# A change to a kernel

A Trainium2 kernel in raw Bass. Each change is traced through the code before it is run; then its result is given, and at the end why.

## The inputs

From the reference program:

~~~python
kernel_name = 'mk_xattn_ffn_d2_seqx_r4_843b65'
~~~

The reference program's inputs, by name, type and shape:

~~~text
x: float32 [2, 512, 256]
ctx_1024: float32 [2, 1024, 256]
fside_Bx16xSxS2_0: float32 [2, 16, 512, 1024]
fside_SxS2_0: float32 [512, 1024]
mask_1x1xSxS2_bk1: bool [1, 1, 512, 1024]
mask_BxS2_bf0: bool [2, 1024]
L0_xattn_Wq: float32 [256, 256]
L0_xattn_bq: float32 [256]
L0_xattn_Wk: float32 [256, 256]
L0_xattn_bk: float32 [256]
L0_xattn_Wv: float32 [256, 256]
L0_xattn_bv: float32 [256]
L0_xattn_Wo: float32 [256, 256]
L0_xattn_bo: float32 [256]
L0_ffn_router_w: float32 [256, 8]
L0_ffn_w0_kernel: float32 [8, 256, 1368]
L0_ffn_w1_kernel: float32 [8, 256, 1368]
L0_ffn_wo_kernel: float32 [8, 1368, 256]
L1_xattn_Wq: float32 [256, 256]
L1_xattn_bq: float32 [256]
L1_xattn_Wk: float32 [256, 256]
L1_xattn_bk: float32 [256]
L1_xattn_Wv: float32 [256, 256]
L1_xattn_bv: float32 [256]
L1_xattn_Wo: float32 [256, 256]
L1_xattn_bo: float32 [256]
L1_ffn_conf_w: float32 [8, 256]
L1_ffn_conf_b: float32 [8]
L1_ffn_gate_w: float32 [8, 1024, 256]
L1_ffn_up_w: float32 [8, 1024, 256]
L1_ffn_down_w: float32 [8, 256, 1024]
L1_ffn_wealth: float32 [8]
~~~

## The kernel

This version passes the check below. Parts that the changes do not touch are left out, as marked.

~~~python
from contextlib import ExitStack, contextmanager
import concourse.bass as bass
from concourse import mybir
F32 = mybir.dt.float32
BF16 = mybir.dt.bfloat16
U8 = mybir.dt.uint8
U32 = mybir.dt.uint32
I32 = mybir.dt.int32
ALU = mybir.AluOpType
ACT = mybir.ActivationFunctionType
AX = mybir.AxisListType
P = 128
# ... lines 13 to 16 left out
DT = D // P
# ... lines 18 to 22 left out
E1, I1 = 8, 1024
TILES = 2 * TOK // P + E1 - 1
# ... lines 25 to 276 left out
def k_stack(pr, sp, l, i, b):
    for r in range(6):
        sp.dma_start(pr.K[b][r * DH:(r + 1) * DH, bass.ds(i % 2, 1)].rearrange("d o h k -> d (o h) k"),
                     pr.t["k_scr"][l, K_PARTS[r], bass.ds(i * (HG * DH), HG * DH), b * SK:(b + 1) * SK]
                     .rearrange("(h d) k -> d h k", h=HG)).then_inc(pr.load[l][b], 16)
def q_stack(pr, sp, l, i, b):
    for r in range(6):
        sp.dma_start(pr.Q[b][r * DH:(r + 1) * DH, bass.ds(i % 2, 1)].rearrange("d o h k -> d (o h) k"),
                     pr.t["q_scr"][l, Q_PARTS[r], bass.ds(i * (HG * DH), HG * DH), b * SQ:(b + 1) * SQ]
# ... lines 286 to 403 left out
def attend(pr, l, m):
    nc, t = pr.nc, pr.t
    with pr.stage() as c:
# ... lines 407 to 441 left out
        with nc.Block() as block:
# ... lines 443 to 473 left out
            def _(pool):
                nc.gpsimd.memset(mpart[:], 1.0).then_inc(init, 1)
                def values(u, i, b):
                    pool.wait_ge(evac_done, u + 1)
                    passed(pool, pool_step)
                    nc.gpsimd.tensor_copy(V[b][:, :, :, 0:DH],
                                          m.vals[:, b * KT:(b + 1) * KT, bass.ds(i * (HG * DH), HG * DH)]
# ... lines 481 to 501 left out
                def cut_mask(kt):
                    x = cols[:, bass.ds(kt, 1)].rearrange("p o q -> p (o q)")
                    part = [cparts[:, k, bass.ds(kt, 1)].rearrange("p o q -> p (o q)") for k in range(3)]
# ... lines 505 to 522 left out
                def unit(i, b, has_next):
                    if has_next:
# ... lines 525 to 537 left out
            def _(pe):
                pe.sem_inc(pv_done, 2)
                def stack(X, rows, k, h, cols):
                    return X[0:rows, bass.ds(k, 1), h, cols].rearrange("r o c -> r (o c)")
# ... lines 542 to 553 left out
                def col_scores(u, i, b, kt, hp):
                    n = u * 16 + kt * 2 + hp
                    slot = hp
                    pe.wait_ge(exp_done, n + 1)
                    for e in range(2):
                        h = 2 * hp + e
                        mm = pe.matmul(st_ps[:, 2 * slot + e], stack(K[b], ROWS, i % 2, h, slice(kt * P, (kt + 1) * P)),
                                       stack(Q[b], ROWS, i % 2, h, slice(0, SQ)),
                                       start=True, stop=False)
                        if l == 0:
                            mm = pe.matmul(st_ps[:, 2 * slot + e], pr.ident_bf[:], m.bias_hi[:, kt], start=False, stop=True)
                        else:
                            for j in range(4):
                                mm = pe.matmul(st_ps[32 * j:32 * j + 32, 2 * slot + e], pr.ident3[:],
# ... lines 568 to 584 left out
                def unit(i, b, has_next):
                    u = i * 2 + b
                    un, nb = nxt(i, b)
                    for kt in range(KT):
                        jobs = list(a_jobs(kt)) if has_next else []
                        if kt == 0 and has_next:
# ... lines 591 to 602 left out
                        if kt == TURN_AT and has_next:
                            turn_max(un, nb, 0)
                    if has_next:
# ... lines 606 to 611 left out
            def _(act):
# ... lines 613 to 615 left out
                def max_row(u, i, b, c2):
                    act.wait_ge(mt_done, u * 2 + c2 + 1)
                    nc.scalar.activation(Q[b][STACK:ROWS, bass.ds(i % 2, 1), 2 * c2:2 * c2 + 2].rearrange("p o h q -> p (o h q)"),
# ... lines 619 to 621 left out
                def unit(i, b, has_next):
                    u = i * 2 + b
                    un, nb = nxt(i, b)
                    for kt in range(KT):
# ... lines 626 to 631 left out
                        if kt == TURN_AT and has_next:
                            max_row(un, i + b, nb, 0)
                    if has_next:
                        max_row(un, i + b, nb, 1)
                    act.wait_ge(pv_done, u * 8 + KT + 2)
                    nc.scalar.activation(m.out[:, bass.ds(i, 1), b], o_ps[:, 0], ACT.Copy).then_inc(evac_done, 1)
                units(act, unit)
            @block.vector
            def _(dve):
# ... lines 641 to 658 left out
                def unit(i, b, has_next):
                    u = i * 2 + b
                    un, nb = nxt(i, b)
                    for kt in range(KT):
                        if has_next:
# ... lines 664 to 767 left out
def moe_capacity(pr):
# ... lines 769 to 771 left out
    with pr.stage() as c:
# ... lines 773 to 862 left out
                    def link(ins):
                        count[0] += 1
                        ins.then_inc(g_step, 1)
                        dve.wait_ge(g_step, count[0])
# ... lines 867 to 926 left out
        with nc.Block() as block:
# ... lines 928 to 945 left out
            def _(pe):
                with pe.Fori(0, E0 // 2) as i:
                    for s in range(2):
                        e = i * 2 + s
                        pe.wait_ge(w_in[s], i * 64 + 64)
                        for j, (h0, hn) in enumerate(HJ):
                            if j >= 4:
                                pe.wait_ge(hid_done, e * NJ + j - 3)
                            for w, off in ((w0[s], 0), (w1[s], 256)):
                                for k in range(DT):
                                    mm = pe.matmul(h_ps[0:hn, j % 4, off:off + 256], w[:, k, h0:h0 + hn],
                                                   ein[:, k, bass.ds(e, 1)],
# ... lines 958 to 987 left out
            def _(dve):
                nc.vector.memset(eout[:, :, :, 0:1], 0.0).then_inc(e_copied, 2)
                with dve.Fori(0, E0 // 2) as i:
                    for s in range(2):
# ... lines 992 to 997 left out
                        nc.vector.tensor_copy(eout[:, bass.ds(e, 1)].rearrange("p o r m -> p (o r m)"),
# ... lines 999 to 1003 left out
def moe_top2(pr):
    nc, t = pr.nc, pr.t
    with pr.stage() as c:
        wg = pr.sb(c, "wg", [P, 2, DT, I1], F32)
# ... lines 1008 to 1012 left out
        table = pr.sb(c, "tile_table", [P, 2 * TILES + E1], I32)
        w_in = [pr.sem(f"w1_in{s}") for s in range(2)]
        def load_weights(sp, e, s):
            sp.dma_start(wg[:, s], t["gateT"][e].rearrange("(t p) i -> p t i", p=P)).then_inc(w_in[s], 16)
            sp.dma_start(wu[:, s], t["upT"][e].rearrange("(t p) i -> p t i", p=P)).then_inc(w_in[s], 16)
            sp.dma_start(wd[:, s], t["downT"][e].rearrange("(t p) d -> p t d", p=P)).then_inc(w_in[s], 16)
        with pr.stage() as c1:
            norm = NormSteps(pr, c1, "fn1")
            cw = pr.sb(c1, "conf_w", [P, DT, E1], F32)
            cb = pr.sb(c1, "conf_b", [P, E1], F32)
            wealth = pr.sb(c1, "wealth", [P, E1], F32)
            g3 = lambda name: pr.sb(c1, name, [P, NT, E1], F32)
            g2 = lambda name: pr.sb(c1, name, [P, NT], F32)
            g1 = lambda name: pr.sb(c1, name, [P, E1], F32)
# ... lines 1027 to 1031 left out
            count, tiles, end, start = g1("count"), g1("tiles"), g1("end"), g1("start")
# ... lines 1033 to 1047 left out
            with nc.Block() as block:
# ... lines 1049 to 1053 left out
                    load_weights(sp, 0, 0)
                    load_weights(sp, 1, 1)
                    sp.wait_ge(norm.s_y, NT)
                    sp.dma_start(t["y_scr"].rearrange("(t p) d -> p t d", p=P), pr.y[:]).then_inc(y_out, 16)
                    sp.wait_ge(y_out, 16)
                @block.gpsimd
                def _(pool):
                    g = nc.gpsimd
                    loose = dict(allow_small_or_imprecise_dtypes=True)
                    g.iota(steps[:], pattern=[[P, 8]], base=0, channel_multiplier=0, **loose).then_inc(iota_done, 1)
                    g.iota(line[:], pattern=[[1, P]], base=0, channel_multiplier=0, **loose).then_inc(iota_done, 1)
                    g.iota(token[:], pattern=[[P, NT]], base=0, channel_multiplier=1, **loose).then_inc(iota_done, 1)
                    norm.pool(pool)
                @block.tensor
                def _(pe):
                    norm.tensor(pe, tps)
                    pe.wait_ge(c_in, 48)
                    pe.wait_ge(norm.s_yT, NT // 2)
                    for g in range(NT):
                        for k in range(DT):
                            mm = pe.matmul(rps[:, 0, g * E1:(g + 1) * E1], pr.yT[:, k, g * P:(g + 1) * P], cw[:, k],
                                           start=(k == 0), stop=(k == DT - 1))
                    mm.then_inc(l_ready, 1)
                    pe.wait_ge(c_done, 1)
                    flat = chosen[:].rearrange("p g e -> p (g e)")
                    pe.matmul(rps[:, 1, 0:NT * E1], pr.lower[:], flat, start=True, stop=True)
                    pe.matmul(rps[:, 2, 0:NT * E1], pr.ones[:], flat, start=True, stop=True).then_inc(r_ready, 1)
                    pe.wait_ge(hot_done, 1)
                    for n in range(2 * NT):
                        mm = pe.matmul(ips[:, 0, 0:TILES], hot_row[:, n], hot_tile[:, n],
                                       start=(n == 0), stop=(n == 2 * NT - 1))
                    mm.then_inc(i_ready, 1)
                @block.scalar
                def _(act):
                    norm.scalar(act, tps)
                    act.wait_ge(z_done, 1)
                    nc.scalar.activation(bids[:], bids[:], ACT.Sigmoid).then_inc(sig_done, 1)
                    act.wait_ge(diff_done, 1)
                    nc.scalar.activation(low[:], low[:], ACT.Exp).then_inc(exp_done, 1)
                @block.vector
                def _(dve):
                    v = nc.vector
                    n_links = [0]
                    def link(ins):
                        n_links[0] += 1
                        ins.then_inc(b_step, 1)
                        dve.wait_ge(b_step, n_links[0])
                    wide = lambda a: a.unsqueeze(2).broadcast_to([P, NT, E1])
                    by_e = lambda a: a.unsqueeze(1).broadcast_to([P, NT, E1])
                    def best(src, value, one_hot):
                        link(v.tensor_reduce(value[:], src[:], AX.X, ALU.max))
                        link(v.tensor_tensor(tmp[:], src[:], wide(value[:]), ALU.is_equal))
                        link(v.tensor_tensor(tmp[:], tmp[:], by_e(pr.desc[:]), ALU.mult))
                        link(v.tensor_reduce(low[:], tmp[:], AX.X, ALU.max))
                        link(v.tensor_tensor(one_hot[:], by_e(pr.desc[:]), wide(low[:]), ALU.is_equal))
                    norm.vector(dve)
                    dve.wait_ge(l_ready, 1)
                    v.tensor_tensor(bids[:], rps[:, 0, 0:NT * E1].rearrange("p (g e) -> p g e", g=NT), by_e(cb[:]),
                                    ALU.add).then_inc(z_done, 1)
                    dve.wait_ge(sig_done, 1)
                    link(v.tensor_tensor(bids[:], bids[:], by_e(wealth[:]), ALU.mult))
                    best(bids, top[0], one[0])
                    link(v.tensor_scalar(tmp[:], one[0][:], -1.0, 1.0, ALU.mult, ALU.add))
                    link(v.tensor_tensor(rest[:], bids[:], tmp[:], ALU.mult))
                    link(v.scalar_tensor_tensor(out=rest[:], in0=one[0][:], scalar=-BIG, in1=rest[:],
                                                op0=ALU.mult, op1=ALU.add))
                    best(rest, top[1], one[1])
                    v.tensor_tensor(chosen[:], one[0][:], one[1][:], ALU.add).then_inc(c_done, 1)
                    v.tensor_tensor(low[:], top[1][:], top[0][:], ALU.subtract).then_inc(diff_done, 1)
                    dve.wait_ge(exp_done, 1)
                    link(v.tensor_scalar(slot_f[:], low[:], 1.0, None, ALU.add))
                    link(v.reciprocal(share[0][:], slot_f[:]))
                    link(v.tensor_tensor(share[1][:], low[:], share[0][:], ALU.mult))
                    dve.wait_ge(r_ready, 1)
                    link(v.memset(count[:], 0.0))
                    for g in range(NT):
                        link(v.tensor_tensor(rank[:, g], rps[:, 1, g * E1:(g + 1) * E1], count[:], ALU.add))
                        link(v.tensor_tensor(count[:], count[:], rps[:, 2, g * E1:(g + 1) * E1], ALU.add))
                    dve.wait_ge(iota_done, 3)
                    grid = big[:, 0:E1]
# ... lines 1134 to 1139 stand in the diff
                    link(v.tensor_tensor(start[:], end[:], tiles[:], ALU.subtract))
                    link(v.tensor_tensor(big[:, :, 0:7], end[:, 0:7].unsqueeze(1).broadcast_to([P, TILES, 7]),
                                         line[:, 0:TILES].unsqueeze(2).broadcast_to([P, TILES, 7]), ALU.is_le))
                    link(v.tensor_reduce(expert[:], big[:, :, 0:7], AX.X, ALU.add))
                    link(v.tensor_tensor(big[:, :, 0:4], expert[:].unsqueeze(2).broadcast_to([P, TILES, 4]),
                                         line[:, 1:8:2].unsqueeze(1).broadcast_to([P, TILES, 4]), ALU.is_equal))
                    link(v.tensor_reduce(odd[:], big[:, :, 0:4], AX.X, ALU.add))
                    link(v.tensor_copy(table[:, 0:TILES], odd[:]))
                    link(v.tensor_scalar(table[:, TILES:2 * TILES], expert[:], 1.0, None, ALU.add))
                    link(v.tensor_scalar(table[:, 2 * TILES:], end[:], 1.0, None, ALU.add))
                    for k in range(2):
                        link(v.tensor_tensor(tmp[:], one[k][:], rank[:], ALU.mult))
                        link(v.tensor_reduce(place[:], tmp[:], AX.X, ALU.add))
                        link(v.tensor_tensor(tmp[:, :, 0:7], place[:].unsqueeze(2).broadcast_to([P, NT, 7]),
                                             steps[:, 1:8].unsqueeze(1).broadcast_to([P, NT, 7]), ALU.is_ge))
                        link(v.tensor_reduce(full[:], tmp[:, :, 0:7], AX.X, ALU.add))
                        link(v.tensor_tensor(tmp[:], one[k][:], by_e(start[:]), ALU.mult))
                        link(v.tensor_reduce(tile_no[:], tmp[:], AX.X, ALU.add))
                        link(v.scalar_tensor_tensor(out=slot_f[:], in0=tile_no[:], scalar=float(P), in1=place[:],
                                                    op0=ALU.mult, op1=ALU.add))
                        link(v.tensor_copy(slots[:, k], slot_f[:]))
                        link(v.tensor_tensor(tile_no[:], tile_no[:], full[:], ALU.add))
                        link(v.scalar_tensor_tensor(out=place_k[k][:], in0=full[:], scalar=-float(P), in1=place[:],
                                                    op0=ALU.mult, op1=ALU.add))
                        link(v.tensor_tensor(hot_row[:, k * NT:(k + 1) * NT],
                                             place_k[k][:].unsqueeze(2).broadcast_to([P, NT, P]),
                                             line[:].unsqueeze(1).broadcast_to([P, NT, P]), ALU.is_equal))
                        mine = hot_tile[:, k * NT:(k + 1) * NT]
                        link(v.tensor_tensor(mine, tile_no[:].unsqueeze(2).broadcast_to([P, NT, TILES]),
                                             line[:, 0:TILES].unsqueeze(1).broadcast_to([P, NT, TILES]), ALU.is_equal))
                        ins = v.tensor_tensor(mine, mine, token[:].unsqueeze(2).broadcast_to([P, NT, TILES]), ALU.mult)
                        if k == 0:
                            link(ins)
                    ins.then_inc(hot_done, 1)
                    dve.wait_ge(i_ready, 1)
                    link(v.tensor_copy(rows[:], ips[:, 0, 0:TILES]))
        now = pr.sb(c, "rows_now", [P, 2], U32)
        xg = pr.sb(c, "xg", [P, 2, D], F32)
        xgT = pr.sb(c, "xg_T", [P, DT, P], F32)
        silu = pr.sb(c, "silu", [P, 2, 512], F32)
        prod = pr.sb(c, "silu_up", [P, 2, 512], F32)
        prodT = pr.sb(c, "silu_up_T", [P, 8, P], F32)
        y_all = pr.sb(c, "y_all", [P, TILES, D], F32)
        back = pr.sb(c, "y_back", [P, NT, 2, D], F32)
        gu_ps = pr.banks(c, "gu_ps", 4)
        tr_ps = pr.banks(c, "pt_ps", 2)
        xt_ps = pr.banks(c, "xt_ps", 1)
        y_ps = pr.banks(c, "y2_ps", 1)
        xg_in = [pr.sem(f"xg_in{s}") for s in range(2)]
        ready, pool_step, now_done, xt_ready, xT_done = (
            pr.sem(x) for x in ("weights_ready", "pool_step", "now_done", "xt_ready", "xT_done"))
        g_ready, u_ready, silu_done, prod_done, tr_ready = (
            pr.sem(x) for x in ("g_ready", "u_ready", "silu_done", "prod_done", "tr_ready"))
        pT_done = [pr.sem("pT_done0"), pr.sem("pT_done1")]
        y_ready, y_copied, y_sent, x_done = (pr.sem(x) for x in ("y2_ready", "y2_copied", "y2_sent", "x2_done"))
        back_in = [pr.sem(f"back_in{g}") for g in range(NT)]
        def tiles_of(eng, tile):
            with eng.Fori(0, TILES // 2) as i:
                for s in range(2):
                    tile(i * 2 + s, i, s, True)
            tile(TILES - 1, TILES // 2, 0, False)
        with nc.Block() as block:
            @block.sync
            def _(sp):
                def arrived(n, s):
# ... lines 1205 to 1217 stand in the diff
                    pool.wait_ge(xt_ready, T + 1)
                    pool.sem_inc(pool_step, 1)
                    nc.gpsimd.tensor_copy(now[:, s:s + 1], rows[:, bass.ds(T, 1)]).then_inc(now_done, 1)
                    pool.wait_ge(now_done, T + 1)
                    pool.sem_inc(pool_step, 1)
                    pool.indirect_dma_start(out=xg[:, s], out_offset=None, in_=t["y_scr"],
                                            in_offset=bass.IndirectOffsetOnAxis(ap=now[:, s:s + 1], axis=0),
                                            bounds_check=TOK - 1).then_inc(xg_in[s], 16)
                tiles_of(pool, lambda T, i, s, has_next: fetch(T, s))
                pool.wait_ge(y_sent, 16 * TILES)
                for g in range(NT):
                    for k in range(2):
                        pool.indirect_dma_start(out=back[:, g, k], out_offset=None, in_=t["row_scr"],
                                                in_offset=bass.IndirectOffsetOnAxis(ap=slots[:, k, g:g + 1], axis=0),
                                                bounds_check=TILES * P - 1).then_inc(back_in[g], 16)
            @block.tensor
            def _(pe):
                pe.sem_inc(xt_ready, 2)
                pe.sem_inc(y_ready, 1)
                def turn_x(T, i, s):
                    pe.wait_ge(xg_in[s], i * 16 + 16)
                    for k in range(DT):
                        mm = pe.transpose(xt_ps[:, 0, k * P:(k + 1) * P], xg[:, s, k * P:(k + 1) * P], pr.ident[:])
                    mm.then_inc(xt_ready, 1)
                def up(w, slot, bank, h, done):
                    for k in range(DT):
                        mm = pe.matmul(gu_ps[:, bank], xgT[:, k], w[:, bass.ds(slot, 1), k, h * 512:(h + 1) * 512],
                                       start=(k == 0), stop=(k == DT - 1))
                    mm.then_inc(done, 1)
                def turn_prod(T, h):
                    pe.wait_ge(prod_done, T * 2 + h + 3)
                    for j in range(4):
                        mm = pe.transpose(tr_ps[:, h, j * P:(j + 1) * P], prod[:, h, j * P:(j + 1) * P], pr.ident[:])
                    mm.then_inc(tr_ready, 1)
                def down(T, slot, h):
                    pe.wait_ge(pT_done[h], T + 1)
                    if h == 0:
                        pe.wait_ge(y_copied, T + 1)
                    for j in range(4 * h, 4 * h + 4):
                        mm = pe.matmul(y_ps[:, 0, 0:D], prodT[:, j], wd[:, bass.ds(slot, 1), j],
# ... lines 1258 to 1281 stand in the diff
                def tile(T, i, s, has_next):
                    for h in range(2):
                        act.wait_ge(g_ready, T * 2 + h + 1)
                        nc.scalar.activation(silu[:, h], gu_ps[:, 2 * h], ACT.Silu).then_inc(silu_done, 1)
                    act.wait_ge(tr_ready, T * 2 + 2)
                    nc.scalar.activation(prodT[:, 4:8], tr_ps[:, 1].rearrange("p (j n) -> p j n", j=4),
                                         ACT.Copy).then_inc(pT_done[1], 1)
                    act.wait_ge(y_ready, T + 2)
                    nc.scalar.activation(y_all[:, bass.ds(T, 1)], y_ps[:, 0, 0:D], ACT.Copy).then_inc(y_copied, 1)
                    act.wait_ge(y_copied, T + 2)
                    act.dma_start(t["row_scr"][bass.ds(T * P, P)], y_all[:, bass.ds(T, 1)]
                                  .rearrange("p o d -> p (o d)")).then_inc(y_sent, 16)
                act.sem_inc(y_copied, 1)
                tiles_of(act, tile)
            @block.vector
            def _(dve):
                def turn_x_out(T):
                    dve.wait_ge(xt_ready, T + 3)
                    nc.vector.tensor_copy(xgT[:], xt_ps[:, 0, 0:D].rearrange("p (k n) -> p k n", k=DT)).then_inc(xT_done, 1)
                def multiply(T, h):
                    dve.wait_ge(silu_done, T * 2 + h + 1)
                    dve.wait_ge(u_ready, T * 2 + h + 1)
                    nc.vector.tensor_tensor(prod[:, h], silu[:, h], gu_ps[:, 2 * h + 1], ALU.mult).then_inc(prod_done, 1)
                def tile(T, i, s, has_next):
                    multiply(T, 0)
                    dve.wait_ge(tr_ready, T * 2 + 1)
                    nc.vector.tensor_copy(prodT[:, 0:4], tr_ps[:, 0].rearrange("p (j n) -> p j n", j=4)).then_inc(pT_done[0], 1)
                    multiply(T, 1)
                    if has_next:
                        turn_x_out(T + 1)
                nc.vector.memset(prod[:, :, 0:1], 0.0).then_inc(prod_done, 2)
                turn_x_out(0)
                tiles_of(dve, tile)
                for g in range(NT):
                    dve.wait_ge(back_in[g], 32)
                    for k in range(2):
                        nc.vector.scalar_tensor_tensor(out=pr.x[:, g], in0=back[:, g, k], scalar=share[k][:, g:g + 1],
                                                       in1=pr.x[:, g], op0=ALU.mult, op1=ALU.add).then_inc(x_done, 1)
                        dve.wait_ge(x_done, 2 * g + k + 1)
def main_program(nc, t, stages=99):
    with ExitStack() as ctx:
        pr = Prog(nc, t)
        pr.x = pr.sb(ctx, "x_tok", [P, NT, D], F32)
        pr.y = pr.sb(ctx, "y_tok", [P, NT, D], F32)
        pr.yT = pr.sb(ctx, "y_T", [P, DT, TOK], F32)
        pr.ident = pr.sb(ctx, "ident", [P, P], F32)
        pr.ident_bf = pr.sb(ctx, "ident_bf", [P, P], BF16)
        pr.ident3 = pr.sb(ctx, "ident3", [3 * 32, 32], BF16)
        pr.K = [pr.sb(ctx, f"k_stack{b}", [P, 2, HG, SK], BF16) for b in range(B)]
        pr.Q = [pr.sb(ctx, f"q_stack{b}", [P, 2, HG, SQ], BF16) for b in range(B)]
        pr.load = [[pr.sem(f"kq_in{l}{b}") for b in range(B)] for l in range(2)]
        pr.V = [pr.sb(ctx, f"v_unit{b}", [P, KT, HG, 32], F32) for b in range(B)]
        pr.lower = pr.sb(ctx, "lower", [P, P], F32)
        pr.ones = pr.sb(ctx, "ones", [P, P], F32)
        pr.desc = pr.sb(ctx, "desc", [P, 8], F32)
        pr.place = pr.sb(ctx, "place", [P, CAP], F32)
        attention_layer(pr, 0)
        if stages >= 2:
            moe_capacity(pr)
        if stages >= 3:
            attention_layer(pr, 1)
        if stages >= 4:
            moe_top2(pr)
        x_out = pr.sem("x_out")
        with nc.Block() as block:
            @block.sync
            def _(sp):
                sp.dma_start(t["out"].rearrange("(t p) d -> p t d", p=P), pr.x[:]).then_inc(x_out, 16)
                sp.wait_ge(x_out, 16)
def laid_out(v):
    import numpy as np
    a = {k: np.asarray(x) for k, x in v.items()}
    T = lambda x: np.ascontiguousarray(np.swapaxes(x, -1, -2))
    flag = lambda x: np.ascontiguousarray(x).view(np.uint32)
    t = {
        "x": a["x"].reshape(TOK, D),
        "ctxT": T(a["ctx_1024"].reshape(B * SK, D)),
        "mask": flag(a["mask_1x1xSxS2_bk1"].reshape(SQ, SK)),
        "maskT": flag(T(a["mask_1x1xSxS2_bk1"].reshape(SQ, SK))),
        "amask": a["fside_SxS2_0"],
# ... lines 1362 to 1399 left out
~~~

## The check

Each version is built for the chip and then run in the instruction-level simulator with its race detector on. The run must end, and the outputs must be finite and agree with the reference within bounds. A version can fail by a data race, a semaphore race, a deadlock, NaN or inf, wrong values, a read of memory that it has not written, or a refusal by the build. The simulator fills memory that was never written with NaN and refuses most reads of bytes that still belong to an earlier tile.

## Change 1, to the kernel above

~~~diff
--- before.py
+++ after.py
@@ -1134,6 +1134,7 @@
                     link(v.tensor_tensor(grid, count[:].unsqueeze(2).broadcast_to([P, E1, 8]),
                                          steps[:].unsqueeze(1).broadcast_to([P, E1, 8]), ALU.is_gt))
                     link(v.tensor_reduce(tiles[:], grid, AX.X, ALU.add))
+                    link(v.tensor_scalar(tiles[:], tiles[:], 1.0, None, ALU.max))
                     link(v.tensor_copy(end[:, 0:1], tiles[:, 0:1]))
                     for e in range(1, E1):
                         link(v.tensor_tensor(end[:, e:e + 1], end[:, e - 1:e], tiles[:, e:e + 1], ALU.add))
@@ -1205,13 +1206,13 @@
                     sp.wait_ge(w_in[s], n * 48 + 48)
                     sp.sem_inc(ready, 1)
                 arrived(0, 0)
+                arrived(0, 1)
                 with sp.Fori(1, E1 // 2) as i:
                     for s in range(2):
                         last = sp.value_load(table[0:1, bass.ds(i * 2 + s - 2 + 2 * TILES, 1)], min_val=1, max_val=TILES + 1)
                         sp.wait_ge(y_ready, last)
                         load_weights(sp, i * 2 + s, s)
-                        arrived(i - 1 + s, 1 - s)
-                arrived(E1 // 2 - 1, 1)
+                        arrived(i, s)
             @block.gpsimd
             def _(pool):
                 def fetch(T, s):
@@ -1258,24 +1259,32 @@
                                        start=(j == 0), stop=(j == 7))
                     if h == 1:
                         mm.then_inc(y_ready, 1)
-                def tile(T, i, s, has_next):
-                    slot = pe.value_load(table[0:1, bass.ds(T, 1)], min_val=0, max_val=1)
+                slot_reg = [pe.alloc_register(f"weight_slot{s}") for s in range(2)]
+                def start(T, s):
+                    pe.reg_load(slot_reg[s], table[0:1, bass.ds(T, 1)])
                     need = pe.value_load(table[0:1, bass.ds(T + TILES, 1)], min_val=1, max_val=E1)
                     pe.wait_ge(ready, need)
                     pe.wait_ge(xT_done, T + 1)
                     pe.wait_ge(prod_done, T * 2 + 1)
-                    up(wg, slot, 0, 0, g_ready)
+                    up(wg, slot_of(s), 0, 0, g_ready)
+                def slot_of(s):
+                    return pe.snap(slot_reg[s], min_val=0, max_val=1)
+                def tile(T, i, s, has_next):
+                    slot = slot_of(s)
                     up(wu, slot, 1, 0, u_ready)
                     pe.wait_ge(prod_done, T * 2 + 2)
                     up(wg, slot, 2, 1, g_ready)
                     turn_prod(T, 0)
                     up(wu, slot, 3, 1, u_ready)
                     down(T, slot, 0)
+                    if has_next:
+                        turn_x(T + 1, i + s, 1 - s)
                     turn_prod(T, 1)
                     if has_next:
-                        turn_x(T + 1, i + s, 1 - s)
+                        start(T + 1, 1 - s)
                     down(T, slot, 1)
                 turn_x(0, 0, 0)
+                start(0, 0)
                 tiles_of(pe, tile)
             @block.scalar
             def _(act):
~~~

### Trace

1. Hunks in order.
 - Hunk 1: a VectorE max with 1.0 on `tiles`, in place, shape [P, E1], chained by `b_step`. Every later `end`, `start`, `expert` and `table` value follows from it.
 - Hunk 2: SP's order of `arrived` calls; touches `w_in[0..1]` and `ready`.
 - Hunk 3: on PE, the head of a tile becomes `start(T, s)` with two slot registers. `start(T+1)` runs before `down(T, slot, 1)`, and `turn_x(T+1)` moves ahead of `turn_prod(T, 1)`. Touches `gu_ps` bank 0, `xgT`, `xt_ps`, `ready`, `xT_done`, `prod_done` and `g_ready`.

2. Does the extra max overflow TILES? `TILES = 2 * TOK // P + E1 - 1`, so 2·TOK/P + 7. With k non-empty experts, the ceilings sum to at most 2·TOK/P + k − 1. The 8 − k empty ones now add one each, giving 2·TOK/P + 7 again. So `end[7]` ≤ TILES, and `max_val=TILES + 1` covers `end + 1`.

3. Is the new operation legal and ordered? `tiles` comes from `g1`, which allocates F32 [P, E1] in SBUF, and the preceding `link(v.tensor_reduce(tiles[:], ...))` writes it. `link` increments `b_step` and waits on it, so the max reads finished data, and the copy to `end[:, 0:1]` waits in turn. `n_links` is counted while tracing, so later wait values shift consistently. In and out are the same addresses, so the half-split port mode cannot corrupt a partial overlap.

4. What does a forced tile for an empty expert contain? No `one[k]` names that expert, so no `hot_tile` entry selects it and the index matmul gives 0 in `rows`. The fetch reads token 0, inside `bounds_check=TOK - 1`. Its `row_scr` rows are written but no `slots` value points at them. `start = end - tiles` shifts the other experts' slots by whole tiles, and the same `end` fills `expert`, so slots and experts agree. Tiles past `end[7]` get expert 7, since only `end[:, 0:7]` is compared. Values stay those of the reference.

5. SP by hand. `arrived(0, 0)`: `w_in[0]` ≥ 48, `ready` = 1. `arrived(0, 1)`: `w_in[1]` ≥ 48, `ready` = 2. Trip i=1, s=0 loads expert 2 and waits `w_in[0]` ≥ 96, making `ready` 3; s=1 loads expert 3, `w_in[1]` ≥ 96, `ready` 4. Trip i=3 ends with `w_in[1]` ≥ 192, `ready` 8. `need` is `expert + 1`, 1 to 8, so the count fits. Each wait asks for all 48 of every load so far on that semaphore, and no second load on it is in flight. This respects the Trainium skill's DMA page: only the full count means the data landed.

6. Can PE wait for weights that wait for PE? `start(T+1)` waits `ready` ≥ expert(T+1)+1 before `down(T, slot, 1)` has raised `y_ready`. At that point `y_ready` is 1 + T (initial 1, one per finished tile). SP loads expert e only after `y_ready` ≥ `end[e-2]` + 1.
 Take T+1 as the first tile of e. Since no expert is empty, T belongs to e−1, so `end[e-2]` ≤ T and SP needs at most T + 1. One tile each: T=1, T+1=2, e=2, `end[0]`=1, SP needs 2, and tile 0 already gave 2. For e=7 with T=6: `end[5]`=6, needs 7, has 7. Without the max, an empty e−1 would make `end[e-2]` = T+1, and the wait would never end; hunk 1 closes exactly this. SP's new blocking on `arrived(i, s)` waits only for its own DMA, so it adds no cycle.

7. Are weights overwritten under a reader? Expert e goes into the slot of e−2. The last tile of e−2 raises `y_ready` on its last `down` matmul, after all its `up` matmuls; the skill's PSUM page says matmuls start and complete in program order. The advanced `up(wg, ...)` issued before that `down` reads the slot of e−1, or of e−2 when the tile belongs to e−2, and then `end[e-2]` is not yet reached. No overlap.

8. `gu_ps` bank 0 and `silu`. `start(T+1)` waits `prod_done` ≥ 2T+3. The memset gives 2, so 2T+3 means `multiply(T, 0)` finished, which itself waited `silu_done` ≥ 2T+1. ACT has therefore finished reading bank 0, DVE has finished bank 1 and `silu[:, 0]`. Thus the later unguarded `up(wu, slot, 1, 0, ...)` is also covered. At that moment DVE may be on bank 3 and ACT on `tr_ps`: other banks. `g_ready` order remains 2T+1, 2T+2, 2T+3.

9. `xgT` and `xt_ps`. `turn_x(T+1)` overwrites `xt_ps`; `start(T)` had already waited `xT_done` ≥ T+1, the end of DVE's copy of tile T. DVE's `turn_x_out(T+1)` waits `xt_ready` ≥ T+4, raised by `turn_x(T+1)` (2 + T + 2), which comes after `up(wu, slot, 3, 1)`, the last reader of `xgT` for T. `start(T+1)` then waits `xT_done` ≥ T+2. The gather of T+1 waits `xt_ready` ≥ T+2, given by `turn_x(T-1)`, so `turn_x` early cannot starve. Trips: T=0 asks `xg_in[1]` ≥ 16, T=1 asks `xg_in[0]` ≥ 32.

10. Is there a cycle among PE, ACT and DVE? Before `start(T+1)` PE has issued `turn_prod(T, 0)`, all four `up`s of T and `turn_x(T+1)`; DVE needs only these plus ACT's `silu` to reach `turn_x_out(T+1)`. ACT reaches tile T after `y_ready` ≥ T+1, from `down(T-1, slot, 1)`, issued before `tile(T)`. `down(T, slot, 1)` needs `pT_done[1]`, which needs `turn_prod(T, 1)`, issued before `start(T+1)`. Every wait points backwards.

11. `y_ps` and `prodT`. The accumulation group in `y_ps` stays open while `up` starts a group in `gu_ps` bank 0; `first_mm` clears only its own bank. ACT's rewrite of `prodT[:, 4:8]` for T+1 waits `tr_ready` ≥ 2T+4, issued after `down(T, slot, 1)`. Clean.

12. Registers. `start(0, 0)` writes `slot_reg[0]` before the loop; tile s=0 snaps it, then writes `slot_reg[1]`; tile s=1 writes `slot_reg[0]` for the next trip; the last tile, s=0, reads what T=TILES−2 wrote. `slot` for `down(T, slot, 1)` comes from the register that `start(T+1, 1 - s)` does not write. Each use is a fresh `snap`. The local name `start` lives in `_(pe)` only, so DVE's `start[:]` tile is not shadowed. `table` is written in the earlier block, as int32. How many registers the builder has is not stated; the two `slot_reg` registers are new, and each `snap` adds to them.

13. Weighing: nothing fails in the traced lines. The riskiest new access is `up(wg, slot_of(s), 0, 0, g_ready)` before `down(T, slot, 1)`, closed for data by `pe.wait_ge(prod_done, T * 2 + 1)` and for progress by the new `ALU.max` line. The forecast is a pass, with a small remainder for register handling in the builder.

Verdict before the run: it passes the check (chance of passing: 89 in 100).

### Result

The version passed the check.

## Why change 1 passed

A near version deadlocked:

~~~text
DeadlockException: Deadlock detected!
simulate(): machine quiescent with 5 timeline(s) still parked — deadlock:
  Core 0: PE waits for SP, SP waits for PE.
  The program has branches, so an instruction said to be still to come may never run.
  Core 0: PE is stuck at I-9779 (RegisterAlu, just before kernel.py:1244): weights_ready (Sem108) is 1 and must be >= 2. SP I-9496 (EventSemaphore, just before kernel.py:1210) would add 1, but comes 5 instructions after I-10576, where SP is stuck; 2 more instructions would add to it.
[cut]
~~~

From that version to this one:

~~~diff
--- before.py
+++ after.py
@@ -1135,4 +1135,5 @@
                                          steps[:].unsqueeze(1).broadcast_to([P, E1, 8]), ALU.is_gt))
                     link(v.tensor_reduce(tiles[:], grid, AX.X, ALU.add))
+                    link(v.tensor_scalar(tiles[:], tiles[:], 1.0, None, ALU.max))
                     link(v.tensor_copy(end[:, 0:1], tiles[:, 0:1]))
                     for e in range(1, E1):
@@ -1206,4 +1207,5 @@
                     sp.sem_inc(ready, 1)
                 arrived(0, 0)
+                arrived(0, 1)
                 with sp.Fori(1, E1 // 2) as i:
                     for s in range(2):
@@ -1211,6 +1213,5 @@
                         sp.wait_ge(y_ready, last)
                         load_weights(sp, i * 2 + s, s)
-                        arrived(i - 1 + s, 1 - s)
-                arrived(E1 // 2 - 1, 1)
+                        arrived(i, s)
             @block.gpsimd
             def _(pool):
~~~

The place where it could break is `start(T + 1, 1 - s)`: it now waits on `ready` before `down(T, slot, 1)` raises `y_ready`. The deciding rule comes from the code: `ready` for the next tile's expert must be reachable with `y_ready` at only T + 1.

The near version ran `arrived(0, 0)`, so `ready` was 1. SP then waited `y_ready` ≥ `last`, which is `end[0]` + 1, before `arrived(i - 1 + s, 1 - s)` could announce expert 1. With T the last tile of expert 0, `y_ready` is T + 1 and SP needs T + 2. That increment sits in `down(T, slot, 1)`, behind PE's wait for `ready` ≥ 2. The message shows this cycle: `weights_ready` is 1 and must be ≥ 2, and SP's add comes after the point where SP is stuck.

Here `arrived(0, 1)` makes `ready` 2 before the loop. `arrived(i, s)` announces expert e right after its own load, which needs only `end[e-2]` + 1.

`ALU.max` with 1.0 guards the remaining case. An empty e−1 would make `end[e-2]` equal T + 1, so SP would need T + 2 again. That case is not run. In the kernel before the change, PE waited on `ready` at the head of a tile, after the previous tile's `down(T, slot, 1)` had been issued, so neither cycle could close.

On a chip. No chip run of this version is shown, and a pass in the simulator leaves that open.

The trace in hindsight. Steps 5 and 6 decided it: `ready` reaches 2 before SP's loop, and SP's need of at most T + 1 is met by `y_ready` = 1 + T. Recounted, e=2 needs 2 and has 2; e=7 needs 7 and has 7. The TILES bound in step 2 and the counts in steps 8 to 11 also hold.

Step 12 has false words: "Each use is a fresh `snap`". In `tile`, `slot = slot_of(s)` is taken once and serves three `up` and two `down` calls. Its other claim, that `start(T + 1, 1 - s)` writes the other register, holds, so nothing rewrites that register while the value is in use.

Step 8 is wrong that "DVE may be on bank 3" when `start(T + 1)` issues its `up`: that call first waits `xT_done` ≥ T + 2, and DVE's `turn_x_out(T + 1)` comes after `multiply(T, 1)`, so DVE has finished bank 3. The conclusion stands. Step 13 credits progress to the `ALU.max` line alone; the near version's fault is closed by the `arrived` lines.

The pass settles the doubt about register count for this build. Steps 3, 8 and 11 take `pr.sb` and `pr.banks` at their names, since their definitions are not printed.

To carry over. When a wait for the next item's weights is moved ahead of the increment that finishes the current item, recount whether the loader's signal can be reached without that increment, at the first switch of expert and across an expert with no tiles.
